# A change to a kernel

A Trainium2 kernel in raw Bass. Each change is traced through the code before it is run; then its result is given, and at the end why.

## The inputs

From the reference program:

~~~python
kernel_name = 'mk_adaln_ffn_d1_seqx_r4_f9f5dc'
~~~

The reference program's inputs, by name, type and shape:

~~~text
x: float32 [64, 64, 1024]
itok_B_8_3872: int32 [64]
L0_cond_log_dt: float32 [64]
L0_cond_C: float32 [64, 64, 2]
L0_cond_log_A_real: float32 [64, 64]
L0_cond_A_imag: float32 [64, 64]
L0_cond_D: float32 [64]
L0_ffn_gate_w: float32 [1024, 8]
L0_ffn_up_w: float32 [1024, 2048]
L0_ffn_down_w: float32 [2048, 1024]
L0_ffn_fc1_w: float32 [1024, 512]
L0_ffn_fc2_w: float32 [512, 1024]
L0_ffn_expert_w: float32 [512, 512]
L0_ffn_ln_gamma: float32 [1024]
L0_ffn_ln_beta: float32 [1024]
~~~

## The kernel

This version passes the check below. Parts that the changes do not touch are left out, as marked.

~~~python
import math
from contextlib import ExitStack
import concourse.bass as bass
from concourse import mybir
F32 = mybir.dt.float32
F16 = mybir.dt.float16
BF16 = mybir.dt.bfloat16
I32 = mybir.dt.int32
I16 = mybir.dt.int16
U8 = mybir.dt.uint8
ALU = mybir.AluOpType
ACT = mybir.ActivationFunctionType
AX = mybir.AxisListType
P = 128
B, H, L = 64, 64, 1024
N = 64
INT, LAT, NE = 2048, 512, 8
KT = L // P
CI = INT // P
CL = LAT // P
NC = CI + CL
PAIRS = H // 2
TILES = PAIRS // 2
LN_EPS = 1e-5
R = 32
KPAD = P + L
FC2_0, W1_0, UP_0, DN_0 = 0, CL, CL + 4, CL + 4 + 2 * KT
PIECES = DN_0 + CI
MAGIC = 1.5 * 2.0 ** 23
TWO_PI = 6.2831850
EXP_MASK = 0x7F800000
TINY = 2.0 ** -40
class Chain:
    def __init__(self, eng, sem):
        self.eng, self.sem, self.count, self.turn, self.per = eng, sem, 0, 0, 0
    def loop(self, turn, per):
        self.start, self.turn, self.per = self.count, turn, per
    def end_loop(self, turns):
        assert self.count - self.start == self.per
        self.count, self.turn = self.start + self.per * turns, 0
    def link(self, ins):
        ins.then_inc(self.sem, 1)
        self.count += 1
        self.eng.wait_ge(self.sem, self.count + self.turn * self.per)
def build(nc, x, itok, log_dt, C, log_A_real, A_imag, D, gate_w, up_w, down_w, fc1_w, fc2_w, expert_w,
          ln_gamma, ln_beta, out):
    k_dram = nc.dram_tensor("k_padded", (2, H, KPAD), F16)
    hid_dram = nc.dram_tensor("hidden_pairs", (PAIRS, P, 2, KT, P), F16)
    relu_dram = nc.dram_tensor("relu_scales", (PAIRS, P), BF16)
    with ExitStack() as top:
        def sb(name, shape, dt, stack=top):
            return stack.enter_context(nc.sbuf_tensor(name, shape, dt))
        W = sb("weights", [P, PIECES + 1, 2 * L], F16)
        gate = sb("gate", [P, KT, 2 * NE], F16)
# ... lines 55 to 59 left out
        scales = sb("scales", [P, 8], F32)
        s_up, s_w1, s_gate, s_down, s_fc2 = (scales[:, k:k + 1] for k in range(5))
# ... lines 62 to 64 left out
        with ExitStack() as both:
            x_mask = sb("x_mask", [P, L], BF16, both)
            mask = sb("mask", [P, KT, B], U8, both)
            prepare(nc, W, raw, gate, id16, ones16, x0, x_mask, mask, pair_scale, s_up, s_w1, s_gate, s_fc2, k_dram,
                    x, itok, log_dt, C, log_A_real, A_imag, D, gate_w, up_w, down_w, fc1_w, fc2_w, expert_w)
            conv(nc, W, raw, gate, id16, ones16, x0, x_mask, mask, pair_scale, rho, energy, scales, k_dram, hid_dram,
                 x, down_w)
        ffn(nc, W, raw, gate, id16, rho, energy, scales, hid_dram, relu_dram, x, ln_gamma, ln_beta, out)
def start_at_one(eng, *sems):
    for s in sems:
        eng.sem_inc(s, 1)
def first(t):
    return isinstance(t, int) and t == 0
def power_scale(dve, link, dst, src, target):
    link(dve.tensor_scalar(dst, src, TINY, None, ALU.max))
    link(dve.tensor_scalar(dst.bitcast(I32), dst.bitcast(I32), EXP_MASK, None, ALU.bitwise_and))
    link(dve.reciprocal(dst, dst))
    link(dve.tensor_scalar(dst, dst, target, None, ALU.mult))
def root_power(dve, link, dst, src, least):
    link(dve.tensor_scalar(dst, src, least, None, ALU.max))
    link(dve.tensor_scalar(dst.bitcast(I32), dst.bitcast(I32), EXP_MASK, None, ALU.bitwise_and))
    link(dve.tensor_scalar(dst.bitcast(I32), dst.bitcast(I32), 0.5, 127.0 * 2.0 ** 22, ALU.mult, ALU.add))
    link(dve.tensor_scalar(dst.bitcast(I32), dst.bitcast(I32), EXP_MASK, None, ALU.bitwise_and))
def norm_scale(dve, link, dst, src, target, least=TINY ** 2):
    root_power(dve, link, dst, src, least)
    link(dve.reciprocal(dst, dst))
# ... lines 91 to 94 left out
def prepare(nc, W, raw, gate, id16, ones16, x0, x_mask, mask, pair_scale, s_up, s_w1, s_gate, s_fc2, k_dram,
            x, itok, log_dt, C, log_A_real, A_imag, D, gate_w, up_w, down_w, fc1_w, fc2_w, expert_w):
    with ExitStack() as ctx:
        def sb(name, shape, dt):
            return ctx.enter_context(nc.sbuf_tensor(name, shape, dt))
        def psum(name, shape, dt=F32):
            return ctx.enter_context(nc.psum_tensor(name, shape, dt))
        def sem(name):
            return ctx.enter_context(nc.semaphore(name))
# ... lines 104 to 111 left out
        big = [sb(f"table{k}", [P, H, R], F32) for k in range(5)]
        id32, ones32 = (W[:, S0 + 14, 2 * LAT + P * k:2 * LAT + P * (k + 2)].bitcast(F32) for k in (1, 3))
        half = sb("half", [P, 1], F32)
        time_row = big[1][:, :, :].rearrange("p h r -> p (h r)")[:, 0:L // 2].bitcast(I16)
        position = big[2][:, 0:P * 4 // R, :].rearrange("p h r -> p (h r)").bitcast(I32).rearrange("p (k b) -> p k b", b=B)
        len_row = big[3][:, 0:B // R, :].rearrange("p h r -> p (h r)").bitcast(I32)
# ... lines 118 to 120 left out
        def cut(n):
            nxt[0] += n
            return small[0:H, nxt[0] - n:nxt[0]]
        logs, C_sb, aim = cut(N + 1), cut(2 * N), cut(N)
        t0, t1, t2, ex, q, p2 = (cut(N + 1) for _ in range(6))
        alpha, w_im, turns, fhalf, sin_w, sin_h = (cut(N) for _ in range(6))
        e_re, e_im, inv, f_re, f_im, s_re, s_im, u0, u1 = (cut(N) for _ in range(9))
        z_rows = cut(4 * P).rearrange("p (z s) -> p z s", z=4)
        kf = big[1][0:R, :, :]
        abs_sum = big[2][0:R, :, 0]
        k_sc = big[3][0:R, :, :]
        k_hi = big[4][0:R, :, :].bitcast(F16)[:, :, 0:R]
        k_lo = big[4][0:R, :, :].bitcast(F16)[:, :, R:2 * R]
# ... lines 134 to 139 left out
        sk = nxt_g[:, 192:256]
        bound = nxt_g[:, 256:260]
        d_row = nxt_g[0:1, 320:320 + H]
        count = nxt_g[:, 384:384 + R]
        z_cols = small[:, nxt[0] + 512:nxt[0] + 512 + 4 * H].rearrange("p (z h) -> p z h", z=4)
# ... lines 145 to 147 left out
        misc = psum("misc", [P, 512])
        z_ps, gate_ps = misc[:, 0:4 * H].rearrange("p (z h) -> p z h", z=4), misc[:, 256:320]
        fc2_ps, sk_ps = misc[:, 320:321], misc[:, 384:448]
        fc1_in, expert_in, cond_in, gate_in, fc2_in = map(sem, ("fc1_in", "expert_in", "cond_in", "gate_in", "fc2_in"))
        up_in = [sem(f"up_in{k}") for k in range(4)]
        consts, consts_a = sem("consts"), sem("consts_a")
        dve_c = sem("dve_chain")
        sines_asked, sines_done, z_ready, z_turned = map(sem, ("sines_asked", "sines_done", "z_ready", "z_turned"))
        ring_full, ring_free = sem("ring_full"), sem("ring_free")
        w1_sq_ready, w1_sq_used, w1_summed = map(sem, ("w1_sq_ready", "w1_sq_used", "w1_summed"))
        up_sq_ready, up_sq_used = sem("up_sq_ready"), sem("up_sq_used")
# ... lines 159 to 168 stand in the diff
            sp.dma_start(logs[:, 0:N], log_A_real).then_inc(cond_in, 16)
            sp.dma_start(logs[:, N:N + 1], log_dt.rearrange("(h o) -> h o", o=1)).then_inc(cond_in, 16)
            sp.dma_start(C_sb, C.rearrange("h n c -> h (n c)")).then_inc(cond_in, 16)
            sp.dma_start(aim, A_imag).then_inc(cond_in, 16)
            sp.dma_start(d_row, D.rearrange("(o h) -> o h", o=1)).then_inc(cond_in, 16)
            for j in range(2):
                sp.dma_start(len_i[j * B:j * B + B, :], itok.rearrange("(b o) -> b o", o=1)).then_inc(len_in, 16)
            sp.dma_start(len_row, itok.rearrange("(o b) -> o b", o=1).to_broadcast([P, B])).then_inc(len_in, 16)
            sp.dma_start(fc1_sb, fc1_w.rearrange("(c p) m -> p c m", p=P)).then_inc(fc1_in, 16)
            sp.dma_start(expert_sb, expert_w.rearrange("(c p) m -> p c m", p=P)).then_inc(expert_in, 16)
            sp.dma_start(raw(FC2_0 + 1, CL), fc2_w.rearrange("(c p) m -> p c m", p=P)).then_inc(fc2_in, 16)
# ... lines 180 to 187 left out
            for part in range(2):
                sp.dma_start(k_dram.ap()[part, :, 0:P], kpad0[0:H, :]).then_inc(k_out, 16)
            sp.wait_ge(k_split, 2)
            for part, k in enumerate((k_hi, k_lo)):
                sp.dma_start(bass.AP(k_dram, part * H * KPAD + P, [[R, R], [KPAD, H], [1, R]]), k).then_inc(k_out, 16)
# ... lines 193 to 195 left out
        def _(pool):
            pool.memset(id32, 0.0).then_inc(consts, 1)
            pool.wait_ge(consts, 1)
            pool.affine_select(out=id32, in_=id32, compare_op=ALU.not_equal, fill=1.0, base=0,
                               pattern=[[-1, P]], channel_multiplier=1).then_inc(consts, 1)
            pool.memset(ones32, 1.0).then_inc(consts, 1)
            pool.memset(ones16[:, :], 1.0).then_inc(consts, 1)
            pool.wait_ge(consts, 2)
            pool.tensor_copy(id16[:, :], id32).then_inc(consts, 1)
            pool.iota(count, pattern=[[1, R]], base=0, channel_multiplier=0,
                      allow_small_or_imprecise_dtypes=True).then_inc(consts_a, 1)
            pool.memset(kpad0, 0.0).then_inc(pad_ready, 1)
# ... lines 208 to 224 stand in the diff
            def up_square(j):
                if j % 4 == 0:
                    act.wait_ge(up_in[j // 4], 16)
                if j >= 2:
                    act.wait_ge(up_sq_used, j - 1)
                act.activation(up_sq[:, j % 2, :], raw(UP_0 + 1 + j)[:, 0, :], ACT.Square).then_inc(up_sq_ready, 1)
            def w1_chunk(k):
                u = 8 + k
                act.wait_ge(ring_full, u + 1)
                if k >= 2:
                    act.wait_ge(w1_sq_used, k - 1)
                act.activation(w1_sq[:, k % 2, :], ring[:, u % 2, :], ACT.Square).then_inc(w1_sq_ready, 1)
# ... lines 237 to 263 stand in the diff
        def _(pe):
            pe.wait_ge(consts, 5)
            pe.wait_ge(fc1_in, 16)
            for u in range(8):
                if u >= 2:
                    pe.wait_ge(ring_free, u - 1)
                for k in range(4):
                    c = u % 2 * 4 + k
                    ins = pe.transpose(ring[:, u % 2, k * P:k * P + P], fc1_sb[:, c, u // 2 * P:u // 2 * P + P], id32)
                ins.then_inc(ring_full, 1)
            pe.wait_ge(expert_in, 16)
            pe.wait_ge(ring_free, 8)
            def w1_colsum(k):
                pe.wait_ge(w1_sq_ready, k + 1)
                pe.matmul(w1_sum[:, :], ones16[:, :], w1_sq[:, k % 2, :], start=(k == 0),
                          stop=(k == KT - 1)).then_inc(w1_sq_used, 1)
            def up_colsum(j):
                pe.wait_ge(up_sq_ready, j + 1)
                for k in range(2):
                    ins = pe.matmul(up_sum[:, j % 2 * 2 + k, :], ones16[:, :], up_sq[:, j % 2, k * 512:k * 512 + 512],
                                    start=(j < 2), stop=(j >= 2 * KT - 2))
                ins.then_inc(up_sq_used, 1)
            def colsums(k):
                w1_colsum(k)
                up_colsum(k)
            for k in range(KT):
                u = 8 + k
                pe.wait_ge(ring_free, u - 1)
                for c in range(CL):
# ... lines 293 to 299 stand in the diff
                    ins.then_inc(z_turned, 1)
# ... lines 301 to 308 stand in the diff
                pe.wait_ge(ring_free, u - 1)
                for k in range(16):
                    h = 16 * g + k
# ... lines 312 to 323 stand in the diff
            chain = Chain(dve, dve_c)
            link = chain.link
            def expm1_parts(v, n):
                a, b, c, qq, pp = t0[:, 0:n], t1[:, 0:n], t2[:, 0:n], q[:, 0:n], p2[:, 0:n]
                link(dve.tensor_scalar(a, v, 1.0 / math.log(2.0), MAGIC, ALU.mult, ALU.add))
                link(dve.tensor_scalar(a, a, MAGIC, None, ALU.subtract))
                link(dve.scalar_tensor_tensor(out=b, in0=a, scalar=-0.693359375, in1=v, op0=ALU.mult, op1=ALU.add))
                link(dve.scalar_tensor_tensor(out=b, in0=a, scalar=2.12194440e-4, in1=b, op0=ALU.mult, op1=ALU.add))
                link(dve.tensor_scalar(qq, b, 1.0 / math.factorial(8), None, ALU.mult))
                for k in range(7, 0, -1):
                    link(dve.scalar_tensor_tensor(out=qq, in0=qq, scalar=1.0 / math.factorial(k), in1=b,
                                                  op0=ALU.add, op1=ALU.mult))
                link(dve.tensor_scalar(a, a, -126.0, 127.0, ALU.max, ALU.min))
                link(dve.tensor_scalar(pp.bitcast(I32), a, 127.0, 2.0 ** 23, ALU.add, ALU.mult))
                link(dve.tensor_tensor(c, pp, qq, ALU.mult))
                return c, pp
            def tt(o, a, b, op):
                link(dve.tensor_tensor(o, a, b, op))
            def to_fraction(o, a, k):
                link(dve.tensor_scalar(k, a, MAGIC, MAGIC, ALU.add, ALU.subtract))
                tt(o, a, k, ALU.subtract)
            dve.wait_ge(cond_in, 80)
            c, pp = expm1_parts(logs, N + 1)
            tt(ex, c, pp, ALU.add)
# ... lines 348 to 351 left out
            to_fraction(turns, u0, u1)
            link(dve.tensor_scalar(u0, w_im, 1.0 / (4.0 * math.pi), None, ALU.mult))
            link(dve.tensor_scalar(u1, u0, MAGIC, MAGIC, ALU.add, ALU.subtract))
            dve.tensor_tensor(fhalf, u0, u1, ALU.subtract).then_inc(sines_asked, 1)
            c, pp = expm1_parts(alpha, N)
            link(dve.scalar_tensor_tensor(out=s_re, in0=pp, scalar=-1.0, in1=c, op0=ALU.add, op1=ALU.add))
            tt(s_im, c, pp, ALU.add)
# ... lines 359 to 362 left out
            link(dve.tensor_tensor(mask[:, :, :], position, len_row.unsqueeze(1).to_broadcast([P, KT, B]),
                                   ALU.is_lt))
            dve.sem_inc(masks_ready, 1)
            dve.wait_ge(sines_done, 2)
            tt(e_im, s_im, sin_w, ALU.mult)
            tt(u0, s_im, sin_h, ALU.mult)
            tt(u0, u0, sin_h, ALU.mult)
            link(dve.scalar_tensor_tensor(out=e_re, in0=u0, scalar=-2.0, in1=s_re, op0=ALU.mult, op1=ALU.add))
            tt(u0, ea, ea, ALU.mult)
            tt(u1, aim, aim, ALU.mult)
            tt(u0, u0, u1, ALU.add)
            link(dve.reciprocal(inv, u0))
            tt(u0, e_im, aim, ALU.mult)
            tt(u1, e_re, ea, ALU.mult)
            tt(u0, u0, u1, ALU.subtract)
            tt(f_re, u0, inv, ALU.mult)
            tt(u0, e_re, aim, ALU.mult)
            tt(u1, e_im, ea, ALU.mult)
            tt(u0, u0, u1, ALU.add)
            link(dve.scalar_tensor_tensor(out=f_im, in0=u0, scalar=-1.0, in1=inv, op0=ALU.mult, op1=ALU.mult))
            cc = C_sb.rearrange("p (n c) -> p n c", c=2)
            tt(u0, f_re, cc[:, :, 0], ALU.mult)
            tt(u1, f_im, cc[:, :, 1], ALU.mult)
            tt(s_re, u0, u1, ALU.subtract)
            tt(u0, f_im, cc[:, :, 0], ALU.mult)
            tt(u1, f_re, cc[:, :, 1], ALU.mult)
            tt(s_im, u0, u1, ALU.add)
            for z, (a, fa, b, fb) in enumerate(((alpha, 1.0, alpha, 1.0), (turns, 1.0, turns, 1.0),
                                                (s_re, 2.0, s_im, -2.0), (s_im, -2.0, s_re, -2.0))):
                link(dve.tensor_scalar(z_rows[:, z, 0:N], a, fa, None, ALU.mult))
                link(dve.tensor_scalar(z_rows[:, z, N:2 * N], b, fb, None, ALU.mult))
            dve.memset(half[0:N, :], 0.25).then_inc(z_ready, 1)
# ... lines 395 to 432 stand in the diff
            gate_in_sb = gate_raw.rearrange("p k e -> p (k e)")
            dve.tensor_tensor(gate_sq, gate_in_sb, gate_in_sb, ALU.mult).then_inc(sums_in, 1)
            dve.wait_ge(fc2_in, 16)
            dve.tensor_reduce(fc2_max, raw(FC2_0 + 1, CL), AX.XY, ALU.max, apply_absolute_value=True).then_inc(sums_in, 1)
            dve.wait_ge(ring_free, 20)
            link(dve.tensor_tensor(kf[0:1, :, 0], kf[0:1, :, 0], d_row, ALU.add))
            dve.tensor_reduce(abs_sum, kf, AX.X, ALU.add, apply_absolute_value=True).then_inc(sums_in, 1)
            dve.wait_ge(sums_out, 2)
            power_scale(dve, link, sk, sk_ps, 2.0 ** 14)
            dve.tensor_tensor(k_sc, kf, sk[0:R, :].unsqueeze(2).to_broadcast([R, H, R]), ALU.mult).then_inc(k_scaled, 1)
            sk2 = sk.rearrange("p (t j) -> p t j", j=2)
# ... lines 444 to 446 left out
            power_scale(dve, link, s_fc2, fc2_ps, 2.0 ** 14)
            dve.wait_ge(w1_sq_used, KT)
# ... lines 449 to 451 left out
            dve.tensor_tensor(k_lo, k_sc, k_hi, ALU.subtract).then_inc(k_split, 1)
            norm_scale(dve, link, s_w1, bound[:, 1:2], 2.0 ** 14)
            link(dve.tensor_reduce(gate_sum, gate_ps.rearrange("p (k e) -> p e k", e=NE), AX.X, ALU.add))
            link(dve.tensor_reduce(gate_hl, gate_sum, AX.X, ALU.max))
            norm_scale(dve, link, s_gate, gate_hl, 2.0 ** 14)
            dve.sem_inc(gate_scaled, 1)
            dve.wait_ge(up_sq_used, 2 * KT)
            link(dve.tensor_reduce(bound[:, 2:3], up_sum[:, :, :], AX.XY, ALU.max))
            norm_scale(dve, link, s_up, bound[:, 2:3], 2.0 ** 14)
            dve.wait_ge(gate_hi, 1)
            link(dve.scalar_tensor_tensor(out=gate[:, :, NE:2 * NE], in0=gate_raw, scalar=s_gate, in1=gate[:, :, 0:NE],
                                          op0=ALU.mult, op1=ALU.subtract))
# ... lines 464 to 469 stand in the diff
    with ExitStack() as ctx:
        def sb(name, shape, dt):
            return ctx.enter_context(nc.sbuf_tensor(name, shape, dt))
        def psum(name, shape, dt=F32):
            return ctx.enter_context(nc.psum_tensor(name, shape, dt))
        def sem(name):
            return ctx.enter_context(nc.semaphore(name))
        xn = sb("xn", [P, 2, L], F32)
        x_hl = sb("x_hl", [P, 2, KT, P], F16)
        uT = sb("uT", [P, 2, 2, KT, P], F16)
        slab = sb("slab", [P, 2, 2, L], F16)
        hid32 = sb("hid32", [P, 2, KT, B], F32)
        hid = sb("hid", [P, 2, 2, KT, P], F16)
# ... lines 483 to 486 left out
        turned = [psum(f"turned{k}", [P, KT, P], F16) for k in range(2)]
        conv_ps = [psum(f"conv_ps{j}", [P, KT, B]) for j in range(2)]
        gram_diag = psum("gram_diag", [P, 512])[:, 0:P]
        squares = psum("squares", [P, L])
# ... lines 491 to 505 left out
        def backwards(part):
            return bass.AP(x_hl, part * L + P - 1, [[2 * L, P], [P, KT], [-1, P]])
        def chunks(rows):
            return rows.rearrange("p (k m) -> p k m", k=KT)
# ... lines 510 to 522 left out
        def _(sp):
            def load_x(t, b):
                load_x_pair(sp, x, xn[:, b, :], t, x_in[b])
            def load_slab(t, j):
                src = bass.AP(k_dram, (2 * t + j) * KPAD + 1, [[1, P], [H * KPAD, 2], [1, L]])
# ... lines 528 to 532 left out
            def step(t, b, more=True):
                if more:
                    sp.wait_ge(x_lo, t + 1)
                    load_x(t + 2, b)
# ... lines 537 to 541 left out
            for b in range(2):
                sp.sem_inc(stored[b], 16)
            load_slab(0, 0)
            load_slab(0, 1)
            load_x(1, 1)
            load_x(2, 0)
            sp.wait_ge(x_lo, 2)
            load_x(3, 1)
# ... lines 550 to 570 left out
        def _(pool):
# ... lines 572 to 575 left out
            def low_half(t, b, j):
                pool.wait_ge(hid_hi, 2 * t + j + 1)
                cols = hid[:, b, :, :, j * B:j * B + B]
                pool.tensor_tensor(cols[:, 1], hid32[:, j, :, :], cols[:, 0], ALU.subtract).then_inc(hid_lo, 1)
# ... lines 580 to 593 left out
        def _(act):
            def x_high(t, b):
# ... lines 596 to 598 left out
                act.activation(backwards(0), chunks(rows(t, b)), ACT.Copy, scale=tau[:, b:b + 1]).then_inc(x_hi, 1)
            def piece_high(p, scale):
                act.wait_ge(piece_lo, 1 + p)
                act.activation(W[:, bass.ds(p, 1), 0:L], W[:, bass.ds(p + 1, 1), :].bitcast(F32), ACT.Copy,
                               scale=scale).then_inc(piece_hi, 1)
# ... lines 604 to 614 left out
            for lo, hi, scale, n in PHASES:
                if lo == 5:
                    act.wait_ge(down_in, 16 * (CI - EARLY))
                for i in loop(act, lo, hi):
                    for b in range(2):
# ... lines 620 to 626 left out
                        piece_high(pieces(t, n)[0], scale)
# ... lines 628 to 633 left out
                        if n == 2:
                            piece_high(pieces(t, n)[1], scale)
            for b in range(2):
                t = PAIRS + b
                piece_high(UP_0 + t - 2, s_down)
# ... lines 639 to 643 left out
        def _(pe):
            def turn(t):
# ... lines 646 to 648 left out
                for k in range(2):
                    for c in range(KT):
                        ins = pe.transpose(turned[k][:, c, :], x_hl[:, k, c, :], id16[:, :])
                ins.then_inc(x_turned, 1)
            def gram(t, b):
                pe.wait_ge(hid_hi, 2 * t + 2)
                pe.wait_ge(gram_used, 1 + t)
                for c in range(KT):
                    ins = pe.matmul(gram_ps, hid[:, b, 0, c, :], hid[:, b, 0, c, :], start=(c == 0), stop=(c == KT - 1))
                ins.then_inc(gram_done, 1)
            def convolve(t, b, before=True):
                pe.wait_ge(u_ready, 2 * t + 2)
                for j in range(2):
# ... lines 662 to 664 left out
                    for d in range(KT):
                        for ks, ku in ((0, 0), (0, 1), (1, 0)):
                            c0 = d * P
                            ins = pe.matmul(conv_ps[j][:, d:KT, :], slab[:, j, ks, c0:c0 + P],
                                            uT[:, b, ku, 0:KT - d, j * B:j * B + B],
                                            start=(d == ks == ku == 0), stop=(d == KT - 1 and ks == 1))
# ... lines 671 to 689 left out
        def _(dve):
# ... lines 691 to 699 left out
            def x_low(t, b):
                dve.wait_ge(x_hi, t + 1)
                dve.scalar_tensor_tensor(out=backwards(1), in0=chunks(rows(t, b)), scalar=tau[:, b:b + 1],
                                         in1=backwards(0), op0=ALU.mult, op1=ALU.subtract).then_inc(x_lo, 1)
# ... lines 704 to 709 left out
            def token_energy(t):
                dve.wait_ge(gram_done, 1 + t + 1)
                link(dve.tensor_tensor(gram_diag, gram_ps, id16[:, :], ALU.mult))
                dve.tensor_reduce(energy[:, bass.ds(t, 1)], gram_diag, AX.X, ALU.add).then_inc(gram_used, 1)
            def piece_low(p, scale):
                dve.wait_ge(piece_hi, p + 1)
                dve.scalar_tensor_tensor(out=W[:, bass.ds(p, 1), L:2 * L], in0=W[:, bass.ds(p + 1, 1), :].bitcast(F32),
                                         scalar=scale, in1=W[:, bass.ds(p, 1), 0:L], op0=ALU.mult,
                                         op1=ALU.subtract).then_inc(piece_lo, 1)
            def step(t, b, scale, n, last=False, scale_down=False):
# ... lines 720 to 722 left out
                if scale_down:
                    dve.wait_ge(down_summed, 1)
                    norm_scale(dve, link, s_down, sum_ps, 2.0 ** 14)
                    dve.sem_inc(down_scaled, 1)
                piece_low(pieces(t, n)[0], scale)
# ... lines 728 to 730 left out
                if n == 2:
                    piece_low(pieces(t, n)[1], scale)
# ... lines 733 to 737 left out
            for lo, hi, scale, n in PHASES:
                if lo == SQUARED:
                    dve.wait_ge(piece_squared, CI)
                    dve.tensor_reduce(down_row[:, :], down_sq[:, :], AX.X, ALU.max).then_inc(rows_squared, 1)
                if hi == PAIRS // 2:
                    hi -= 1
                for i in loop(dve, lo, hi):
                    if hi - lo > 1:
                        chain.loop(i - lo, 2 * 6)
                    for b in range(2):
                        step(2 * i + b, b, scale, n, scale_down=first_down(lo, b))
                if hi - lo > 1:
# ... lines 750 to 762 stand in the diff
    with ExitStack() as ctx:
        def sb(name, shape, dt):
            return ctx.enter_context(nc.sbuf_tensor(name, shape, dt))
        def psum(name, shape, dt=F32):
            return ctx.enter_context(nc.psum_tensor(name, shape, dt))
        def sem(name):
            return ctx.enter_context(nc.semaphore(name))
        hid = sb("hid_tile", [P, 2, 2, 2, KT, P], F16)
        h_hl = sb("h_hl", [P, HR, 2, TT], F16)
        r_buf = sb("r_buf", [P, 2, TT], F32)
        h32 = sb("h32", [P, 2, TT], F32)
        route = sb("route", [P, TT], F32)
        gamma = sb("gamma", [P, L], F32)
        beta = sb("beta", [P, L], F32)
        z = raw(PIECES)[:, 0, :].rearrange("p (b m) -> p b m", b=2)
        ones32 = sb("ones_f", [P, P], F32)
        xr = sb("xr", [P, 2, L], F32)
        theta = rho[:, :]
        k_route = energy[:, :]
        relu_scale = sb("relu_scale", [P, TT], BF16)
        tmp = sb("tmp", [P, 4], F32)
        g_lo, logits, top = (sb(name, [P, 2, NE], F32)[:, :, :] for name in ("g_lo", "logits", "top"))
        s_tok = sb("s_tok", [P, 2], F32)
        diag = route[:, :].rearrange("p (s m) -> p s m", s=2)
        stats = sb("stats", [P, 2, 6], F32)
        mv = sb("mv", [P, 2], F32)
        ln = sb("ln", [P, 6], F32)
        acc = psum("acc", [P, 2, 2, 512])
        up_ps = psum("up_ps", [P, 3, 512])
        route_bank = psum("route_bank", [P, 512])
        gate_ps = route_bank[:, 0:4 * NE].rearrange("p (s e) -> p s e", s=2)
        route_ps = route_bank[:, TT:2 * TT].rearrange("p (s m) -> p s m", s=2)
        nu_ps = up_ps[0:PAIRS, 2, TT:TT + P]
        nu, nu_rows = z[:, 0, 0:PAIRS], z[0:PAIRS, 0, 64:128].bitcast(BF16)
        nu16, id_bf = z[:, 0, 128:144].bitcast(BF16), z[:, 0, 192:256].bitcast(BF16)
# ... lines 798 to 800 left out
        ln_in, dve_c, consts = sem("ln_in"), sem("dve_chain3"), sem("consts3")
# ... lines 802 to 818 left out
        def _(sp):
            def load_hid(T, b):
                for s in range(2):
                    sp.dma_start(hid[:, b, s, :, :, :].rearrange("p a k m -> p (a k m)"),
                                 hid_dram.ap()[bass.ds(2 * T + s, 1), :, :, :, :].rearrange("o p a k m -> p (o a k m)")
                                 ).then_inc(hid_in[b], 16)
            def load_x(T):
                for s in range(2):
                    if not first(T):
                        sp.wait_ge(out_stored[s], 32 * T)
                    for j in range(2):
                        sp.dma_start(xr[j * B:j * B + B, s, :],
                                     x[:, bass.ds(4 * T + 2 * s + j, 1), :].rearrange("b o l -> (b o) l")
                                     ).then_inc(xr_in[s], 16)
            def load_relu_scale(T):
                sp.wait_ge(up_free, 1 + T * NC - CL)
                sp.dma_start(relu_scale[:, :], bass.AP(relu_dram, T * TT, [[0, P], [1, TT]])).then_inc(relu_scale_in, 16)
            def store_out(T):
                for s in range(2):
                    sp.wait_ge(z_added, 1 + 4 * T + 2 * s + 2)
                    for j in range(2):
# ... lines 840 to 851 stand in the diff
                    T = 2 * i + b
                    sp.wait_ge(up_done, (T - 1) * NC)
                    load_hid(T, b)
                    store_out(T - 2)
                    load_x(T - 1)
                    load_relu_scale(T)
            store_out(TILES - 2)
            load_x(TILES - 1)
            store_out(TILES - 1)
            for s in range(2):
                sp.wait_ge(out_stored[s], 32 * TILES)
        @block.gpsimd
        def _(pool):
            def low_half(T, c):
# ... lines 866 to 868 left out
                pool.tensor_tensor(h_hl[:, c % HR, 1, :], h32[:, c % 2, :], h_hl[:, c % HR, 0, :],
                                   ALU.subtract).then_inc(h_lo, 1)
            pool.memset(ones32[:, :], 1.0).then_inc(consts, 1)
            pool.wait_ge(ln_in, 32)
            def gamma_half(T, s):
                for k in range(2):
                    pool.wait_ge(z_done, 1 + 4 * T + 2 * s + k + 1)
                    pool.tensor_tensor(z[:, k, :], z[:, k, :], gamma[:, k * 512:k * 512 + 512],
                                       ALU.mult).then_inc(z_scaled, 1)
            def tile(T, more):
                for c in range(2, NC):
                    low_half(T, c)
                    if c in (9, 11):
                        s = (c - 9) // 2
                        pool.wait_ge(xr_in[s], 32 * T + 32)
                        pool.tensor_tensor(xr[:, s, :], xr[:, s, :], beta[:, :], ALU.add).then_inc(xb_done, 1)
                for s in range(2):
                    gamma_half(T, s)
                    if more:
                        low_half(T + 1, s)
            low_half(0, 0)
            low_half(0, 1)
# ... lines 891 to 898 stand in the diff
                act.wait_ge(up_free, 1 + n + 1)
                if c < CI:
                    if c >= 2:
                        act.wait_ge(h_lo, n - 1)
                    act.activation(h32[:, c % 2, :], r_buf[:, c % 2, :], ACT.Square).then_inc(squared, 1)
                act.wait_ge(down_done, 1 + T * NC + max(c + 1 - HR, 0))
                if c < CI:
                    act.activation(h_hl[:, c % HR, 0, :], r_buf[:, c % 2, :], ACT.Square).then_inc(h_hi, 1)
                else:
                    act.activation(h_hl[:, c % HR, 0, :], h32[:, c % 2, :], ACT.Copy).then_inc(h_hi, 1)
            def root(T, s):
                act.wait_ge(root_asked, 2 * T + s + 1)
                act.activation(ln[:, 1:2], ln[:, 0:1], ACT.Sqrt).then_inc(root_done, 1)
            def norm(T, s):
                act.wait_ge(norm_ready, 2 * T + s + 1)
                for k in range(2):
                    act.wait_ge(z_added, 1 + 4 * T + (k + 1) * s)
                    act.activation(z[:, k, :], acc[:, s, k, :], ACT.Identity, bias=ln[:, 5:6],
                                   scale=ln[:, 4:5]).then_inc(z_done, 1)
            def tile(T, more):
                for c in range(1, NC):
                    split(T, c)
                root(T, 0)
                norm(T, 0)
                root(T, 1)
# ... lines 924 to 929 left out
        def _(pe):
# ... lines 931 to 934 left out
            def up(T, c, b):
                pe.wait_ge(up_free, 1 + T * NC + max(c - 2, 0))
                for k in range(KT):
                    if c < CI:
                        piece, col = UP_0 + 2 * k + c // 8, c % 8 * P
                    else:
                        piece, col = W1_0 + k // 2, k % 2 * LAT + (c - CI) * P
                    stat = [W[:, piece, a * L + col:a * L + col + P] for a in range(2)]
                    mov = [hid[:, b, :, a, k, :] for a in range(2)]
                    ins = three(slot_of(c), stat, mov, k == 0, k == KT - 1)
                ins.then_inc(up_done, 1)
            def down(T, c):
                pe.wait_ge(h_lo, T * NC + c + 1)
                piece = DN_0 + c if c < CI else FC2_0 + c - CI
                for s in range(2):
                    for k in range(2):
                        stat = [h_hl[:, c % HR, a, s * P:s * P + P] for a in range(2)]
                        mov = [W[:, piece, a * L + k * 512:a * L + k * 512 + 512] for a in range(2)]
# ... lines 953 to 956 left out
            def gate_logits(T, b):
                pe.wait_ge(diag_ready, 1 + T)
                for s in range(2):
                    for k in range(KT):
                        for a in ((0, 1) if k == 0 else (1, 0)):
                            w = NE if a else 2 * NE
                            ins = pe.matmul(gate_ps[:, s, 0:w], hid[:, b, s, a, k, :], gate[:, k, 0:w],
                                            start=(k == a == 0), stop=(k == KT - 1 and a == 0), skip_group_check=bool(a))
# ... lines 965 to 981 left out
                            ins.then_inc(route_done, 1)
                        if c == LAG:
                            pe.wait_ge(z_done, 1 + 4 * T)
                        if c >= LAG:
                            down(T, c - LAG)
                    for c in range(NC - LAG, NC):
                        down(T, c)
        @block.vector
        def _(dve):
            chain = Chain(dve, dve_c)
            link = chain.link
# ... lines 993 to 1009 stand in the diff
            dve.tensor_copy(nu16, nu).then_inc(nu_ready, 1)
            dve.wait_ge(nu_turned, 1)
            dve.tensor_copy(nu_rows, nu_ps).then_inc(nu_copied, 1)
            tt(theta, theta, nu, ALU.mult)
            tt(theta, theta, theta, ALU.mult)
            for factor in (s_up, s_down, s_up):
                link(dve.tensor_scalar(theta, theta, factor, 2.0 ** 62, ALU.mult, ALU.min))
            link(dve.scalar_tensor_tensor(out=theta, in0=theta, scalar=LN_EPS, in1=theta,
                                          op0=ALU.mult, op1=ALU.mult))
            tt(k_route, nu, nu, ALU.mult)
            link(dve.tensor_scalar(k_route, k_route, q, None, ALU.mult))
            def carry_wait():
                dve.tensor_copy(tmp[0:1, 3:4], tmp[0:1, 2:3])
            def route_weights(T):
                dve.wait_ge(gate_done, T + 1)
                link(dve.tensor_copy(g_lo, gate_ps[:, :, NE:2 * NE]))
                tt(logits, gate_ps[:, :, 0:NE], g_lo, ALU.add)
                carry_wait()
                dve.max(top[:, 0, :], logits[:, 0, :])
                link(dve.max(top[:, 1, :], logits[:, 1, :]))
                tt(s_tok[:, :], top[:, :, 0], top[:, :, 1], ALU.add)
                for s in range(2):
                    link(dve.tensor_scalar(diag[:, s, :], id16[:, :], s_tok[:, s:s + 1], k_route[:, bass.ds(2 * T + s, 1)],
                                           ALU.mult, ALU.mult))
                dve.sem_inc(diag_ready, 1)
            def evacuate(T, c):
                n = T * NC + c
# ... lines 1037 to 1042 left out
            def layernorm(T, s):
# ... lines 1044 to 1051 left out
                dve.tensor_tensor(ln[:, 0:1], mv[:, 1:2], theta[:, bass.ds(2 * T + s, 1)], ALU.add).then_inc(root_asked, 1)
                dve.wait_ge(root_done, 2 * T + s + 1)
                link(dve.reciprocal(ln[:, 2:3], ln[:, 1:2]))
                link(dve.scalar_tensor_tensor(out=ln[:, 3:4], in0=ln[:, 0:1], scalar=ln[:, 2:3], in1=ln[:, 2:3],
                                              op0=ALU.mult, op1=ALU.mult))
                link(dve.tensor_scalar(ln[:, 3:4], ln[:, 3:4], -0.5, 1.5, ALU.mult, ALU.add))
                dve.wait_ge(z_done, 1 + 4 * T + 2 * s)
                tt(ln[:, 4:5], ln[:, 2:3], ln[:, 3:4], ALU.mult)
                dve.scalar_tensor_tensor(out=ln[:, 5:6], in0=mv[:, 0:1], scalar=-1.0, in1=ln[:, 4:5],
                                         op0=ALU.mult, op1=ALU.mult).then_inc(norm_ready, 1)
            def add_z(T, s):
                for k in range(2):
# ... lines 1064 to 1068 left out
                    dve.tensor_tensor(cols, cols, z[:, k, :], ALU.add).then_inc(z_added, 1)
# ... lines 1070 to 1100 left out
def kernel(**inputs):
# ... lines 1102 to 1110 left out
    args.append(nc.dram_tensor("out_0", (B, H, L), F32, kind="ExternalOutput").ap())
# ... lines 1112 to 1114 left out
~~~

## The check

Each version is built for the chip and then run in the instruction-level simulator with its race detector on. The run must end, and the outputs must be finite and agree with the reference within bounds. A version can fail by a data race, a semaphore race, a deadlock, NaN or inf, wrong values, a read of memory that it has not written, or a refusal by the build. The simulator fills memory that was never written with NaN and refuses most reads of bytes that still belong to an earlier tile.

## Change 1, to the kernel above

~~~diff
--- before.py
+++ after.py
@@ -159,10 +159,15 @@
         table_asked, table_done, tables = map(sem, ("table_asked", "table_done", "tables"))
         sums_in, sums_out, k_ready, k_scaled, k_split, k_out = map(
             sem, ("sums_in", "sums_out", "k_ready", "k_scaled", "k_split", "k_out"))
+        decay_ready, decay_asked = sem("decay_ready"), sem("decay_asked")
         gate_scaled, gate_hi = sem("gate_scaled"), sem("gate_hi")
         pad_ready, down_in = sem("pad_ready"), sem("down_early")
         len_in, iotas, masks_ready, x_masked = map(sem, ("len_in", "iotas", "masks_ready", "x_masked0"))
         x_in = sem("x_in")
+        def wide(col):
+            return col.unsqueeze(2).to_broadcast([P, H, R])
+        def steps(row):
+            return row.unsqueeze(1).to_broadcast([P, H, R])
         block = ctx.enter_context(nc.Block())
         @block.sync
         def _(sp):
@@ -208,17 +213,21 @@
             pool.iota(time_row, pattern=[[1, L]], base=0, channel_multiplier=0).then_inc(iotas, 1)
             pool.iota(position, pattern=[[P, KT], [0, B]], base=0, channel_multiplier=1).then_inc(iotas, 1)
             pool.wait_ge(masks_ready, 1)
+            pool.wait_ge(decay_ready, 1)
+            pool.tensor_tensor(big[1][:, :, :], wide(z_cols[:, 0, :]), steps(count), ALU.mult).then_inc(decay_asked, 1)
             pool.wait_ge(x_in, 32)
             pool.tensor_tensor(x0, x0, x_mask[:, :], ALU.mult).then_inc(x_masked, 1)
+            pool.wait_ge(table_done, 4)
+            pool.tensor_tensor(big[0][:, :, :], big[0][:, :, :], big[1][:, :, :], ALU.mult).then_inc(tables, 1)
         @block.scalar
         def _(act):
+            act.wait_ge(sines_asked, 1)
+            act.activation(sin_w, turns, ACT.Sin, scale=TWO_PI).then_inc(sines_done, 1)
+            act.activation(sin_h, fhalf, ACT.Sin, scale=TWO_PI).then_inc(sines_done, 1)
             for u in range(8):
                 act.wait_ge(ring_full, u + 1)
                 act.activation(fc1T[:, u // 2, u % 2 * 512:u % 2 * 512 + 512], ring[:, u % 2, :],
                                ACT.Copy).then_inc(ring_free, 1)
-            act.wait_ge(sines_asked, 1)
-            act.activation(sin_w, turns, ACT.Sin, scale=TWO_PI).then_inc(sines_done, 1)
-            act.activation(sin_h, fhalf, ACT.Sin, scale=TWO_PI).then_inc(sines_done, 1)
             def table(n, func, t, scale=1.0):
                 act.wait_ge(table_asked, n)
                 act.activation(t[:, :, :], t[:, :, :], func, scale=scale).then_inc(table_done, 1)
@@ -237,27 +246,29 @@
                 act.activation(raw(W1_0 + 1 + k // 2)[:, 0, k % 2 * 512:k % 2 * 512 + 512], ring[:, u % 2, :],
                                ACT.Copy).then_inc(ring_free, 1)
                 up_square(k)
-            for k in range(5):
+            for k in range(4):
                 w1_chunk(k)
             table(1, ACT.Sin, big[0], TWO_PI)
+            w1_chunk(4)
+            table(2, ACT.Sin, big[3], TWO_PI)
             w1_chunk(5)
+            table(3, ACT.Sin, big[4], TWO_PI)
+            act.wait_ge(decay_asked, 1)
+            act.activation(big[1][:, :, :], big[1][:, :, :], ACT.Exp).then_inc(table_done, 1)
+            table(4, ACT.Exp, big[2])
             w1_chunk(6)
-            table(3, ACT.Sin, big[3], TWO_PI)
             w1_chunk(7)
-            table(4, ACT.Sin, big[4], TWO_PI)
-            table(2, ACT.Exp, big[1])
-            table(5, ACT.Exp, big[2])
-            for j in range(KT, KT + 4):
-                up_square(j)
             for g in range(4):
                 u = 16 + g
                 act.wait_ge(ring_full, u + 1)
                 act.activation(kf[:, 16 * g:16 * g + 16, :], ring[0:R, u % 2, :].rearrange("p (h r) -> p h r", r=R),
                                ACT.Copy).then_inc(ring_free, 1)
-            for j in range(KT + 4, 2 * KT):
+            for j in range(KT, 2 * KT - 2):
                 up_square(j)
             act.wait_ge(k_scaled, 1)
             act.activation(k_hi, k_sc, ACT.Copy).then_inc(k_split, 1)
+            for j in range(2 * KT - 2, 2 * KT):
+                up_square(j)
             act.wait_ge(gate_scaled, 1)
             act.activation(gate[:, :, 0:NE], gate_raw, ACT.Copy, scale=s_gate).then_inc(gate_hi, 1)
         @block.tensor
@@ -293,7 +304,7 @@
                     ins = pe.matmul(ring[:, u % 2, :], fc1T[:, c, k * P:k * P + P], expert_sb[:, c, :],
                                     start=(c == 0), stop=(c == CL - 1))
                 ins.then_inc(ring_full, 1)
-                if k == 1:
+                if k == 0:
                     pe.wait_ge(z_ready, 1)
                     for z in range(4):
                         ins = pe.transpose(z_ps[:, z, :], z_rows[:, z, :], id32[0:H, 0:H])
@@ -301,8 +312,6 @@
                 if k:
                     colsums(k - 1)
             colsums(KT - 1)
-            for j in range(KT, KT + 4):
-                up_colsum(j)
             pe.wait_ge(tables, 2)
             for g in range(4):
                 u = 16 + g
@@ -312,12 +321,14 @@
                     ins = pe.matmul(ring[0:R, u % 2, k * R:k * R + R], big[3][:, h, :], big[0][:, h, :],
                                     start=True, stop=True)
                 ins.then_inc(ring_full, 1)
+            for j in range(KT, KT + 2):
+                up_colsum(j)
             pe.wait_ge(sums_in, 2)
             pe.matmul(fc2_ps, ones32, fc2_max, start=True, stop=True)
             pe.matmul(gate_ps, ones32, gate_sq, start=True, stop=True).then_inc(sums_out, 1)
             pe.wait_ge(sums_in, 3)
             pe.matmul(sk_ps, ones32[0:R, :], abs_sum, start=True, stop=True).then_inc(sums_out, 1)
-            for j in range(KT + 4, 2 * KT):
+            for j in range(KT + 2, 2 * KT):
                 up_colsum(j)
         @block.vector
         def _(dve):
@@ -395,38 +406,31 @@
             link(dve.memset(half[N:P, :], 0.0))
             dve.wait_ge(z_turned, 1)
             link(dve.tensor_copy(z_cols, z_ps))
+            dve.sem_inc(decay_ready, 1)
             dve.wait_ge(consts_a, 1)
-            def wide(col):
-                return col.unsqueeze(2).to_broadcast([P, H, R])
-            def steps(row):
-                return row.unsqueeze(1).to_broadcast([P, H, R])
             t_alpha, t_turns, p1, pq = (z_cols[:, z, :] for z in range(4))
             b0, b1, b2, b3, b4 = (b_[:, :, :] for b_ in big)
             tt(b0, wide(t_turns), steps(count), ALU.mult)
             link(dve.tensor_scalar(b0, b0, half[:, 0:1], None, ALU.add))
             link(dve.tensor_scalar(b1, b0, MAGIC, MAGIC, ALU.add, ALU.subtract))
             dve.tensor_tensor(b0, b0, b1, ALU.subtract).then_inc(table_asked, 1)
-            dve.wait_ge(table_asked, 1)
-            dve.tensor_tensor(b1, wide(t_alpha), steps(count), ALU.mult).then_inc(table_asked, 1)
             link(dve.tensor_scalar(t_turns, t_turns, float(R), None, ALU.mult))
             link(dve.tensor_scalar(b2[:, :, 0], t_turns, MAGIC, MAGIC, ALU.add, ALU.subtract))
             tt(t_turns, t_turns, b2[:, :, 0], ALU.subtract)
-            link(dve.tensor_scalar(t_alpha, t_alpha, float(R), None, ALU.mult))
+            link(dve.tensor_scalar(sk, t_alpha, float(R), None, ALU.mult))
             tt(b2, wide(t_turns), steps(count), ALU.mult)
             link(dve.tensor_scalar(b3, b2, MAGIC, MAGIC, ALU.add, ALU.subtract))
             dve.tensor_tensor(b3, b2, b3, ALU.subtract).then_inc(table_asked, 1)
-            dve.wait_ge(table_asked, 3)
+            dve.wait_ge(table_asked, 2)
             link(dve.tensor_scalar(b2, b2, 0.25, None, ALU.add))
             link(dve.tensor_scalar(b4, b2, MAGIC, MAGIC, ALU.add, ALU.subtract))
             dve.tensor_tensor(b4, b2, b4, ALU.subtract).then_inc(table_asked, 1)
-            dve.wait_ge(table_asked, 4)
-            dve.tensor_tensor(b2, wide(t_alpha), steps(count), ALU.mult).then_inc(table_asked, 1)
+            dve.wait_ge(table_asked, 3)
+            dve.tensor_tensor(b2, wide(sk), steps(count), ALU.mult).then_inc(table_asked, 1)
             dve.wait_ge(table_done, 3)
             tt(b3, b3, wide(pq), ALU.mult)
             tt(b4, b4, wide(p1), ALU.mult)
             tt(b3, b3, b4, ALU.add)
-            dve.wait_ge(table_done, 4)
-            dve.tensor_tensor(b0, b0, b1, ALU.mult).then_inc(tables, 1)
             dve.wait_ge(table_done, 5)
             dve.tensor_tensor(b3, b3, b2, ALU.mult).then_inc(tables, 1)
             dve.wait_ge(gate_in, 16)
@@ -464,6 +468,7 @@
 def conv(nc, W, raw, gate, id16, ones16, x0, x_mask, mask, pair_scale, rho, energy, scales, k_dram, hid_dram, x, down_w):
     EARLY = 10
     s_up, s_w1, s_gate, s_down, s_fc2 = (scales[:, k:k + 1] for k in range(5))
+    root, q, aux = (scales[:, k:k + 1] for k in range(5, 8))
     PHASES = ((1, 2, s_fc2, 2), (2, 3, s_w1, 2), (3, 5, s_up, 2), (5, 9, s_up, 1), (9, 10, s_down, 1),
               (10, PAIRS // 2, s_down, 1))
     SQUARED = 9
@@ -750,13 +755,23 @@
                     chain.end_loop(hi - lo)
             step(PAIRS - 2, 0, s_down, 1)
             step(PAIRS - 1, 1, s_down, 1, last=True)
+            link(dve.tensor_tensor(aux, s_w1, s_gate, ALU.mult))
+            link(dve.tensor_tensor(aux, aux, s_fc2, ALU.mult))
+            link(dve.reciprocal(q, aux))
+            for factor in (s_up, s_down, s_up):
+                link(dve.tensor_tensor(q, q, factor, ALU.mult))
+            link(dve.tensor_scalar(q, q, 2.0 ** -60, 2.0 ** 60, ALU.max, ALU.min))
+            link(dve.reciprocal(aux, q))
+            link(dve.tensor_scalar(aux, aux, 1.0, None, ALU.min))
+            root_power(dve, link, root, aux, 2.0 ** -100)
+            link(dve.tensor_scalar(root, root, 2.0 ** -8, None, ALU.mult))
             for b in range(2):
                 for j in range(2):
                     mask_hid(PAIRS - 2 + b, j)
                 piece_low(UP_0 + PAIRS - 2 + b, s_down)
                 token_energy(PAIRS - 2 + b)
 def ffn(nc, W, raw, gate, id16, rho, energy, scales, hid_dram, relu_dram, x, ln_gamma, ln_beta, out):
-    s_up, s_w1, s_gate, s_down, s_fc2 = (scales[:, k:k + 1] for k in range(5))
+    s_up, s_down, root, q = (scales[:, k:k + 1] for k in (0, 3, 5, 6))
     TT = 2 * P
     HR = 4
     LAG = 3
@@ -840,12 +855,14 @@
                         sp.dma_start(out[:, bass.ds(4 * T + 2 * s + j, 1), :].rearrange("b o l -> (b o) l"),
                                      xr[j * B:j * B + B, s, :]).then_inc(out_stored[s], 16)
             load_hid(0, 0)
-            load_hid(1, 1)
-            load_x(0)
             sp.wait_ge(nu_copied, 1)
             sp.dma_start(relu_dram.ap(), nu_rows).then_inc(nu_stored, 16)
             sp.wait_ge(nu_stored, 16)
             sp.dma_start(relu_scale[:, :], bass.AP(relu_dram, 0, [[0, P], [1, TT]])).then_inc(relu_scale_in, 16)
+            load_hid(1, 1)
+            load_x(0)
+            sp.dma_start(gamma[:, :], ln_gamma.rearrange("(o l) -> o l", o=1).to_broadcast([P, L])).then_inc(ln_in, 16)
+            sp.dma_start(beta[:, :], ln_beta.rearrange("(o l) -> o l", o=1).to_broadcast([P, L])).then_inc(ln_in, 16)
             load_relu_scale(1)
             with sp.Fori(1, TILES // 2) as i:
                 for b in range(2):
@@ -891,8 +908,6 @@
             tiles(pool, tile)
         @block.scalar
         def _(act):
-            act.dma_start(gamma[:, :], ln_gamma.rearrange("(o l) -> o l", o=1).to_broadcast([P, L])).then_inc(ln_in, 16)
-            act.dma_start(beta[:, :], ln_beta.rearrange("(o l) -> o l", o=1).to_broadcast([P, L])).then_inc(ln_in, 16)
             start_at_one(act, z_done)
             def split(T, c):
                 n = T * NC + c
@@ -993,17 +1008,6 @@
             def tt(o, a, b_, op):
                 link(dve.tensor_tensor(o, a, b_, op))
             start_at_one(dve, up_free, diag_ready, z_added)
-            root, q = tmp[:, 0:1], tmp[:, 1:2]
-            tt(tmp[:, 2:3], s_w1, s_gate, ALU.mult)
-            tt(tmp[:, 2:3], tmp[:, 2:3], s_fc2, ALU.mult)
-            link(dve.reciprocal(q, tmp[:, 2:3]))
-            for factor in (s_up, s_down, s_up):
-                tt(q, q, factor, ALU.mult)
-            link(dve.tensor_scalar(q, q, 2.0 ** -60, 2.0 ** 60, ALU.max, ALU.min))
-            link(dve.reciprocal(tmp[:, 2:3], q))
-            link(dve.tensor_scalar(tmp[:, 2:3], tmp[:, 2:3], 1.0, None, ALU.min))
-            root_power(dve, link, root, tmp[:, 2:3], 2.0 ** -100)
-            link(dve.tensor_scalar(root, root, 2.0 ** -8, None, ALU.mult))
             norm_scale(dve, link, k_route, energy[:, :], 0.5, TINY)
             link(dve.tensor_scalar(nu, k_route, root, None, ALU.mult))
             link(dve.tensor_copy(id_bf, id16[:, :]))
~~~

### Trace

1. The hunks in order.
 - prepare, semaphores: `decay_ready` and `decay_asked` are added; `wide` and `steps` move up.
 - Pool: after `masks_ready` and `decay_ready` it writes `big[1]` from `z_cols[:, 0, :]` and `count`, incrementing `decay_asked`. After `table_done` 4 it writes `big[0]`, incrementing `tables`.
 - Scalar head: the two Sin activations move ahead of the `fc1T` copies.
 - Scalar middle: tables are renumbered and interleaved with chunks; Exp on `big[1]` waits on `decay_asked`; up squares move later.
 - PE: z transposes move to k == 0; up column sums move after the kernel matmuls.
 - Vector: `decay_ready` is raised after `z_cols`; the decay product and the b0 product leave; the R-scaled alpha goes to `sk`.
 - conv: `root`, `q`, `aux` are scales columns 5 to 7; their arithmetic runs at the tail of conv.
 - ffn: takes `root` and `q` from scales; the gamma and beta loads move from Scalar to Sync; `load_hid(1, 1)` and `load_x(0)` move after the relu-scale round trip.

2. The table counters. Vector raises `table_asked` with b0 (1), b3 (2), b4 (3), b2 (4). Scalar runs `table(1)` on `big[0]`, `table(2)` on `big[3]`, `table(3)` on `big[4]`, then the decay Exp, then `table(4)` on `big[2]`. All five raise `table_done` from one engine: values 1 to 5. Vector's `dve.wait_ge(table_done, 3)` covers b3 and b4, value 4 covers b0 and b1 for Pool, and value 5 covers b2. Does b2 change while b3's subtraction still reads it? `dve.wait_ge(table_asked, 2)` precedes the +0.25, so that closes. The counts agree.

3. `tables` now gets one increment from Pool and one from Vector. PE waits for 2, which needs both, so it does not matter which comes first.

4. The alpha columns. Earlier `t_alpha` was scaled in place; Pool now reads `z_cols[:, 0, :]` with no ordering against later Vector work. The new line is `link(dve.tensor_scalar(sk, t_alpha, float(R), None, ALU.mult))`, so column 0 is only read. `t_turns` is `z_cols[:, 1, :]`, disjoint. `sk` is `nxt_g[:, 192:256]`, disjoint from `count` at 384, and is rewritten by `power_scale` only after `sums_out` 2, long after `wide(sk)` is read. No conflict there.

5. Who owns `big[1]` when Pool writes it? Pool's sequence is
 `pool.wait_ge(masks_ready, 1)`, `pool.wait_ge(decay_ready, 1)`, then `pool.tensor_tensor(big[1][:, :, :], wide(z_cols[:, 0, :]), steps(count), ALU.mult)`.
 Vector's sequence around the signal is
 `link(dve.tensor_copy(z_cols, z_ps))`, `dve.sem_inc(decay_ready, 1)`, `dve.wait_ge(consts_a, 1)`, the b0 product, the half add, then
 `link(dve.tensor_scalar(b1, b0, MAGIC, MAGIC, ALU.add, ALU.subtract))` and `dve.tensor_tensor(b0, b0, b1, ALU.subtract).then_inc(table_asked, 1)`.
 Here `b1` is unpacked from `big`, so it is `big[1]`: all 128 partitions, 64 * 32 fp32 = 8192 bytes a partition, the very bytes Pool writes. Does anything order the two? `decay_ready` goes to 1 before Vector has written b1. Pool's later waits, `x_in` and `table_done` 4, come after its write. Vector has no wait on `decay_asked`; the only waiter printed is Scalar.
 In the passing version the decay product was on Vector after `dve.wait_ge(table_asked, 1)`, which followed the last b1 read. That wait left with the block, and Pool received no equivalent. The Trainium skill describes the engines as parallel, coordinated through semaphores only, and calls unsynchronised access to the same memory a real hazard.

6. Following it with the signal at 1: Pool may start at once over 2048 elements per partition while Vector does the b0 product and the half add, each also 2048 elements, then writes b1. Pool writing and Vector writing b1 are unordered, and Pool writing and Vector reading b1 are too. If Pool's result lands first, Vector's rounding overwrites the decay argument and Exp works on integers; if it lands between, the fraction in b0 is wrong. Shared-port blocking between Vector and Pool is no ordering, only a delay. So the pair is a conflict on every schedule under a detector that looks for ordering edges.

7. Other uses of `big[1]`: `time_row` lies in it and is read for masking, on left-out lines; `masks_ready` is Pool's gate there. `kf` is written after `ring_full` 17, which follows `tables` 2, hence after Pool's read of b1. Pool's own read of `count` has no printed wait on `consts_a` ahead of it.

8. Deadlock on Scalar and PE. The Sin pair waits on `sines_asked`, which Vector raises after `cond_in` without needing the ring. PE's z transposes need `z_ready`, hence `sines_done` 2, given early. After chunk 3 Scalar waits on table 1, which needs `z_turned` from k == 0: given. Up squares 8 to 11 need up to 10 column sums, which j = 8 and 9 supply; `up_square(12)` needs colsum 10, after `sums_in` 3, which needs `ring_free` 20, already given by the kf loop. `k_scaled` comes from Vector after `sums_out` 2. Squares 14 and 15 need 13 and 14 sums, available. No cycle.

9. conv tail and ffn. `scales` is [P, 8], so columns 5 to 7 exist; `root_power` writes `root` from `aux` with links. `q` is written before ffn reads it. `ln_in` still reaches 32, now from Sync, after `nu_copied`; Vector's route to that runs through the `nu` chain and one PE transpose, with no printed need for gamma. No fault seen.

10. Weighing: the counters, the operands and the blocking order hold. The overlap on `big[1]` between Pool's decay product and Vector's rounding scratch lacks any edge in either direction and is met before any output exists. Damaged values would be a consequence, met later. The forecast is a data race reported in prepare.

Verdict before the run: it fails with a data race (chance of passing: 4 in 100).

### Result

The version failed with a data race.

~~~text
RaceCondition: Single-core race (core 0)
WRITE(table1) without proper synchronization with prior op WRITE(table1) which is Pool instruction #15, but this WRITE is only synchronized with Pool instructions through #14.
Prior Instruction I-97 :  PL TensorTensor wait:S[decay_ready]>=1 out=[dt.float32@table1_set:[[2048, 128], [1, 2048]]] in=[dt.float32@weights_set+38471:[[41984, 128], [1, 64], [0, 32]], dt.float32@weights_set+38343:[[41984, 128], [0, 64], [1, 32]]] op=AluOpType.mult  update:S[decay_asked]++1
Current Instruction I-602 : DVE TensorScalarPtr wait:S[dve_chain]>=77 out=[dt.float32@table1_set:[[2048, 128], [1, 2048]]] in=[dt.float32@table0_set:[[2048, 128], [1, 2048]], 12582912, 12582912] op0=AluOpType.add reverse0=False op1=AluOpType.subtract reverse1=False apply_transpose=False is_tensor_scalar_addr=False is_scalar_tensor_tensor=False is_tensor_tensor_scan=False negate_second_output=False  update:S[dve_chain]++1
~~~

## Trying a fix

Step 5 found this: `table1` is `big[1]`, I-97 is Pool's decay product and I-602 Vector's rounding into `b1`, ordered with Pool only through #14. Separately, moving the scale arithmetic left `carry_wait` reading `tmp[0:1, 2:3]` with no printed write, likely a hidden second fault.

~~~diff
--- before.py
+++ after.py
@@ -413,6 +413,6 @@
             tt(b0, wide(t_turns), steps(count), ALU.mult)
             link(dve.tensor_scalar(b0, b0, half[:, 0:1], None, ALU.add))
-            link(dve.tensor_scalar(b1, b0, MAGIC, MAGIC, ALU.add, ALU.subtract))
-            dve.tensor_tensor(b0, b0, b1, ALU.subtract).then_inc(table_asked, 1)
+            link(dve.tensor_scalar(b4, b0, MAGIC, MAGIC, ALU.add, ALU.subtract))
+            dve.tensor_tensor(b0, b0, b4, ALU.subtract).then_inc(table_asked, 1)
             link(dve.tensor_scalar(t_turns, t_turns, float(R), None, ALU.mult))
             link(dve.tensor_scalar(b2[:, :, 0], t_turns, MAGIC, MAGIC, ALU.add, ALU.subtract))
@@ -1009,4 +1009,5 @@
                 link(dve.tensor_tensor(o, a, b_, op))
             start_at_one(dve, up_free, diag_ready, z_added)
+            link(dve.memset(tmp[:, 2:3], 0.0))
             norm_scale(dve, link, k_route, energy[:, :], 0.5, TINY)
             link(dve.tensor_scalar(nu, k_route, root, None, ALU.mult))
~~~

Vector's scratch becomes `b4`, whose next write already follows `dve.wait_ge(table_asked, 2)`; Scalar touches it only after count 3. No cross-engine wait stood between the two places, so earlier use of `b4` needs no new edge, and Pool alone writes `big[1]` then. The linked memset gives `carry_wait` written bytes outside any loop count. Left-out aliases or uses of the scales columns remain the risk, but passing is likely. Chance of passing: 85 in 100.

The patched version passed the check.

The pass confirms that moving the rounding scratch off `big[1]` closes the reported race; the patched version was not run on a chip. The patch cures the fault and adds no wait between engines (the linked memset waits only on Vector's own chain), so Pool's product may still overlap Vector's work. A Pool wait for `table_asked` 1 would also serve, but would give up part of that overlap. No run tested the `tmp` memset alone, so its need is not proven.

## Why change 1 failed

The deciding rule is the message's: a write must be synchronised with the other engine's earlier write to the same bytes. Before the change both were Vector's, and `dve.wait_ge(table_asked, 1)` followed the scratch's last read. A chip is exposed too (not run): the Trainium skill says engines run in parallel and calls unsynchronised access to one memory a real hazard. A late rounding write would replace the decay argument.

The trace in hindsight. Step 5 decided it, finding `big[1]` shared with no edge either way, and the message confirms the write pair. Recounted: 64 * 32 = 2048 elements, 8192 bytes; `table_done` reaches 5, `tables` 2.

Step 9 goes too far in "No fault seen": the change drops the writes to `tmp[:, 2:3]` and keeps `dve.tensor_copy(tmp[0:1, 3:4], tmp[0:1, 2:3])` in `carry_wait`, a read of a column that no printed line of the failing version writes. The patched version writes it with a memset. The failing run stopped earlier and the pass had the memset in place, so this suspected second fault was never shown by a run. Step 10 carries the same miss where it says that the operands hold.

Step 7 found no printed wait on `consts_a` ahead of Pool's read of `count`; the patched version leaves that read as it was and passed. Its `masks_ready` remark rests on left-out lines.

To carry over. When a product moves to another engine behind a new ready signal, list every use of its destination buffer, scratch uses included, that the ready signal does not cover, and find another wait that orders it with the product, or move that use to another buffer. When a block of writes is removed, look for remaining reads of the same columns.
